# A change to a kernel

A Trainium2 kernel in raw Bass. Each change is traced through the code before it is run; then its result is given, and at the end why.

## The inputs

The reference program's inputs, by name, type and shape:

~~~text
x: float32 [4, 512, 256]
ctx_1024: float32 [4, 512, 256]
mask_SxS2_bk1: bool [512, 512]
L0_xattn_Wq: float32 [256, 256]
L0_xattn_bq: float32 [256]
L0_xattn_Wk: float32 [256, 256]
L0_xattn_bk: float32 [256]
L0_xattn_Wv: float32 [256, 256]
L0_xattn_bv: float32 [256]
L0_xattn_Wo: float32 [256, 256]
L0_xattn_bo: float32 [256]
L0_ffn_W1: float32 [8, 256, 1024]
L0_ffn_b1: float32 [8, 1024]
L0_ffn_W2: float32 [8, 1024, 256]
L0_ffn_b2: float32 [8, 256]
L0_ffn_Wr: float32 [256, 8]
L0_ffn_br: float32 [8]
L1_xattn_wq_w: float32 [256, 1024]
L1_xattn_wq_b: float32 [1024]
L1_xattn_wk_w: float32 [256, 1024]
L1_xattn_wk_b: float32 [1024]
L1_xattn_wv_w: float32 [256, 1024]
L1_xattn_wv_b: float32 [1024]
L1_xattn_mk: float32 [1, 128, 1024]
L1_xattn_mv: float32 [1, 128, 1024]
L1_xattn_wo_w: float32 [1024, 256]
L1_xattn_wo_b: float32 [256]
L1_ffn_qweights: int32 [6, 256, 256]
L1_ffn_scales: float32 [6, 256, 16]
L1_ffn_biases: float32 [6, 256]
L1_ffn_lora_a: float32 [6, 32, 256]
L1_ffn_lora_b: float32 [6, 256, 32]
L1_ffn_ln_gamma: float32 [3, 256]
L1_ffn_ln_beta: float32 [3, 256]
~~~

## The kernel

This version passes the check below. Parts that the changes do not touch are left out, as marked.

~~~python
from contextlib import ExitStack
import concourse.bass as bass
from concourse import mybir
F32 = mybir.dt.float32
F32R = mybir.dt.float32r
BF16 = mybir.dt.bfloat16
I32 = mybir.dt.int32
U32 = mybir.dt.uint32
U8 = mybir.dt.uint8
ALU = mybir.AluOpType
ACT = mybir.ActivationFunctionType
AX = mybir.AxisListType.X
P = 128
B, S, D = 4, 512, 256
# ... lines 15 to 29 left out
KT1 = NT + 1
# ... lines 31 to 36 left out
class Count:
    def __init__(self, sem, per, before=0, first=0):
        self.sem, self.per, self.before, self.first = sem, per, before, first
    def at(self, b, n):
        assert isinstance(b, int) or self.first * self.per + self.before + n > 0
        return b * self.per + (self.before + n)
    def wait(self, eng, b, n):
        at = self.at(b, n)
        if not isinstance(at, int) or at > 0:
            eng.wait_ge(self.sem, at)
    def wait_apart(self, eng, b, n, met, at):
        value = self.at(b, n)
        if not isinstance(value, int):
            value = eng.to_reg(value)
        eng.wait_ge(met, at)
        eng.wait_ge(self.sem, value)
def attention0(nc, x_all, A, held):
    with ExitStack() as ctx:
# ... lines 55 to 101 left out
        MAX2, EARLY2 = ("maximum", "maximum"), ("early", "early")
        SCORE2 = ("score", "score", "bias")
        STEPS = (("query", *SCORE2, *MAX2, "times_v"),
                 ("key", *SCORE2, *MAX2),
                 (*SCORE2, *MAX2, "times_v"),
                 (*SCORE2, *MAX2),
                 (*SCORE2, *MAX2, "times_v"),
                 (*SCORE2, *MAX2),
                 (*SCORE2, "times_v", "turn", *EARLY2),
                 ("sums", *SCORE2, *EARLY2, "rows"))
        N_EARLY = 2 * len(EARLY2)
        PARTS = len(STEPS)
        N_MAX = G0 * NT
        def steps(g, j, ahead):
            for what in STEPS[j]:
                if what in ("query", "key") and (g % 2 or g and not ahead):
# ... lines 118 to 122 left out
                if what in ("maximum", "turn") and g + 1 >= NG0 and not ahead:
# ... lines 124 to 127 left out
        FILLS = {"query": 1, "key": 1, "maximum": 1, "early": 1, "turn": 1, "rows": NT, "sums": 1}
        DVE_FILLS = {"maximum": 1, "early": 1, "rows": NT}
# ... lines 130 to 170 left out
        def _(sp):
# ... lines 172 to 184 left out
            def bring(half, group, n):
                stack, parts = halves[n]
                at = PAIR0 // 2 * (half % 2) + G0 // 2 * group
# ... lines 188 to 192 left out
            def stack(b, half):
                for n in range(2):
                    split_ready.wait(sp, b, 2 * half + n + 1)
                    bring(half, 0, n)
            def stack_last(half):
                for n in range(2):
                    bring(half, 1, n)
# ... lines 200 to 258 left out
        def _(act):
# ... lines 260 to 265 left out
            def project(b, half, n, m):
                split_ready.wait(act, b, 2 * half + n - 1)
                for count in stacked:
                    count.wait(act, b, 16 * 12 * half)
                at = half % 2
# ... lines 271 to 274 left out
            def exps(b, g, j):
                s_full.wait(act, b, PARTS * g + j + 1)
                if g or j >= 4:
                    pv_done.wait(act, b, NT * g + j // 2 - 1)
                act.activation(probs[:, j % 4, :, :], p_s[:, j % 2, :, :], ACT.Exp).then_inc(exp_done.sem, 1)
            def read_output(b, g):
                pv_done.wait(act, b, NT * (g + 1))
                act.activation(o_norm[:, g, :], p_o[:], ACT.Copy).then_inc(o_read.sem, 1)
# ... lines 283 to 290 left out
            def turn(b, ahead):
                fill = Fill()
                for g in range(NG0):
                    for j in range(PARTS):
                        heads = 0
                        for what in steps(g, j, ahead):
                            if what in ("query", "key"):
                                m = fill.bank()
                                m_full.wait(act, b, fill.n)
                                project(b, g // 2 + 1, ("query", "key").index(what), m)
# ... lines 301 to 303 left out
                            elif what == "score":
                                heads += 1
                                if heads == 2:
                                    exps(b, g, j)
                            elif what == "times_v" and j == 0 and g:
                                read_output(b, g - 1)
# ... lines 310 to 312 left out
                read_output(b, NG0 - 1)
# ... lines 314 to 323 left out
        def _(dve):
# ... lines 325 to 355 left out
            def split(b, half, n):
                hi_ready.wait(dve, b, 2 * half + n + 1)
                if n == 0:
                    for count in stacked:
                        count.wait(dve, b, 16 * 12 * half)
                dve.tensor_tensor(lo[:, n, :], full[:, n, :], hi[:, n, :].bitcast(F32),
                                  ALU.subtract).then_inc(split_ready.sem, 1)
            def maximum(b, fill, g, i):
# ... lines 364 to 377 left out
            def normalize(b, fill, g):
                m = fill.bank()
                m_full.wait(dve, b, fill.n)
                dve.tensor_tensor(o_norm[:, g, :], o_norm[:, g, :], m, ALU.mult).then_inc(norm_ready.sem, 1)
            def normalize_last(b, fill, freed):
# ... lines 383 to 386 left out
                m_free.wait(dve, b, freed)
                o_last = o_norm[:, NG0 - 1, :]
                dve.tensor_tensor(o_last, o_last, recip[:], ALU.mult).then_inc(norm_ready.sem, 1)
            def turn(b, ahead):
                fill = Fill()
                freed = 0
                for g in range(NG0):
                    i, early = N_EARLY, 0
                    for j in range(PARTS):
                        for what in steps(g, j, ahead):
                            freed += DVE_FILLS.get(what, 0)
                            if what == "maximum":
                                maximum(b, fill, g + 1, i)
                                i += 1
                            elif what == "early":
                                maximum(b, fill, g + 2, early)
# ... lines 403 to 407 left out
                            elif what == "sums":
                                normalize(b, fill, g - 1)
# ... lines 410 to 419 left out
                normalize_last(b, fill, freed + 1)
# ... lines 421 to 458 left out
            for i in range(N_MAX):
                maximum(-1, fill, NG0, i)
            turn_maxima(-1, fill, NG0)
            for i in range(N_EARLY):
                maximum(-1, fill, NG0 + 1, i)
# ... lines 464 to 468 left out
        def _(pe):
            class Banks(Fill):
                def __init__(self, b, start=0, freed=0):
                    super().__init__(start)
                    self.b, self.freed, self.readers = b, freed, []
                def free(self, count=m_free, n=None):
# ... lines 475 to 477 left out
                    if n is None:
                        self.freed += 1
                        n = self.freed
# ... lines 481 to 491 left out
            def project(b, banks, half, n):
                m = banks.free(hi_ready, 2 * half + n + 1)
                if half == 2:
                    if n == 0:
                        m_free.wait(pe, b, banks.freed)
# ... lines 497 to 499 left out
                at = P * (half % 2)
# ... lines 501 to 512 left out
            def maximum(b, banks, g, i):
# ... lines 514 to 520 left out
            def turn_maxima(b, banks, g):
                m = banks.free(nm_ready, g + 1)
                m_free.wait(pe, b, banks.freed)
# ... lines 524 to 532 left out
            def score(b, g, j, i):
                kt, slot = j // 2, j % 2
                n = PARTS * g + j
                if j == 0 and i == 0:
                    nm_in.wait(pe, b, 16 * (g + 1))
                if n >= 2 and i == 0:
                    exp_done.wait(pe, b, n - 1)
                rows, pair = slice(HALF * i, HALF * (i + 1)), G0 // 2 * g + slot
                pe.matmul(p_s[:, slot, i, :], k_stack[rows, pair, P * kt:P * (kt + 1)], q_stack[rows, pair, :],
                          start=True, stop=False)
            def add_mask(j):
                kt, slot = j // 2, j % 2
                for i, bias in ((0, bias_k), (1, bias_s)):
                    for half in range(2):
                        keys = slice(HALF * half, HALF * (half + 1))
                        rows = keys if i == 0 else slice(HALF * (1 - half), HALF * (2 - half))
                        mm = pe.matmul(p_s[keys, slot, i, :], ident_b[rows, rows], bias[rows, kt, :], start=False, stop=True)
                mm.then_inc(s_full.sem, 1)
            def times_v(b, g, kt):
                exp_done.wait(pe, b, PARTS * g + 2 * kt + 2)
                if kt == 0 and g:
                    o_read.wait(pe, b, g)
                for i in range(G0):
                    h = G0 * g + i
                    mm = pe.matmul(p_o[SLOT * i:SLOT * (i + 1), :], v[:, kt, h, :],
                                   probs[:, (2 * kt + i // 2) % 4, i % 2, :], start=(kt == 0), stop=(kt == NT - 1))
                mm.then_inc(pv_done.sem, 1)
            def turn(b, ahead):
# ... lines 561 to 563 left out
                for g in range(NG0):
                    i, early = N_EARLY, 0
                    for j in range(PARTS):
                        head = 0
                        for what in steps(g, j, ahead):
                            if what in ("query", "key"):
                                project(b, banks, g // 2 + 1, ("query", "key").index(what))
                            elif what == "maximum":
                                maximum(b, banks, g + 1, i)
                                i += 1
                            elif what == "early":
                                maximum(b, banks, g + 2, early)
# ... lines 576 to 578 left out
                            elif what == "score":
                                score(b, g, j, head)
                                head += 1
                            elif what == "bias":
                                add_mask(j)
                            elif what == "times_v" and j:
                                times_v(b, g, j // 2 - 1)
                            elif what == "times_v" and g:
                                times_v(b, g - 1, NT - 1)
# ... lines 588 to 591 left out
                times_v(b, NG0 - 1, NT - 1)
# ... lines 593 to 606 left out
                assert not ahead or (banks.n == m_full.per and banks.freed == m_free.per)
# ... lines 608 to 616 left out
            for i in range(N_MAX):
                maximum(-1, banks, NG0, i)
            turn_maxima(-1, banks, NG0)
            for i in range(N_EARLY):
                maximum(-1, banks, NG0 + 1, i)
# ... lines 622 to 660 left out
def mixture_attention1(nc, x_all, A, held):
    with ExitStack() as ctx:
# ... lines 663 to 686 left out
        probs = sb("probs", [P, KT1, 2, S])
# ... lines 688 to 700 left out
        before = small[:, 0:P]
# ... lines 702 to 725 left out
        first = sb("first", [P, E])
        slot_f = sb("slot_f", [P, N_TILES])
        owner_f = sb("owner_f", [P, TILES])
        b1 = sb("b1", [P, RING, FC])
        ctx_t = held.ctx_t
        xn_t = sb("xn_t", [P, DC, S])
        stats = sb("stats", [P, NT, 6])
        mean_var = sb("mean_var", [P, NT, 2])
        rstd = sb("rstd", [P, NT])
        hi = sb("hi", [P, 2, S], F32R)
        lo = sb("lo", [P, 2, S], F32R)
        mem_hl = sb("mem_hl", [P, 2, PAIRS, MEM], F32R)
        mem_h1 = sb("mem_h1", [ROWS, 2, PAIRS, MEM], F32R)
        mem_v = sb("mem_v", [P, HD])
        max_ctx = sb("max_ctx", [P, 2 * NT])
        max_mem = sb("max_mem", [P, 2 * NT])
        mx = sb("mx", [P, 2 * NT])
        neg_max = sb("neg_max", [2 * NT, P], F32R)
        recip = sb("recip", [P, S])
        p_s = ps("p_s", [P, 2, 2, S])
        M_BANKS = 3
        p_mo = ps("p_mo", [P, M_BANKS + 1, S])
        p_m, p_o = p_mo[:, 0:M_BANKS, :], p_mo[:, M_BANKS, :]
        p_h = p_s[:].rearrange("p a i n -> p (a i) n")
        p_y = p_mo[:, 3, 0:D]
        p_t = p_mo[:, 0, 0:DC * CT].rearrange("p (c n) -> p c n", c=DC)
        p_ht = p_mo[:, 1:3, :].rearrange("p a (c n) -> p (a c) n", n=CT)
        p_l = p_m[:, 1, 0:N_TILES * E].rearrange("p (t e) -> p t e", e=E)
        p_rank, p_rank_sum = p_mo[:, 2, 0:N_TILES * E], p_mo[:, 3, 0:N_TILES * E]
        cleared, e_filled, e_consts, e_loaded = sem("cleared"), sem("e_filled"), sem("e_consts"), sem("e_loaded")
        e_stats_done, e_rstd_ready, e_xn_ready = sem("e_stats_done"), sem("e_rstd_ready"), sem("e_xn_ready")
        e_turned_rows, copied, l_full = sem("e_turned_rows"), sem("copied"), sem("l_full")
        shifted_ready, exps_ready, hot_ready = sem("shifted_ready"), sem("exps_ready"), sem("hot_ready")
        ranked, step_done = sem("ranked"), sem("step_done")
        slots_ready, owner_ready, scattered = sem("slots_ready"), sem("owner_ready"), sem("scattered")
        rows_in, w1_in, w2_in = ([sem(f"{k}_in{r}") for r in range(RING)] for k in ("rows", "w1", "w2"))
        turned, rows_t_ready = sem("turned"), sem("rows_t_ready")
        h_full, h_copied, ht_full = sem("h_full"), sem("h_copied"), sem("ht_full")
# ... lines 764 to 774 stand in the diff
            for what in STEPS[kt]:
                if what == "value" and (p % 2 or p == PAIRS - 2 and not ahead):
                    continue
                if what == "rows" and (p != PAIRS - 4 or not ahead):
                    continue
                if what == "out" and (p != 1 or not behind):
                    continue
                if what == "total" and p == 0 and not behind:
                    continue
                if what == "turn" and p == 0 and not behind:
                    continue
                if not ahead and (what in ("query", "key") and p + BRING >= PAIRS
                                  or what == "maximum" and p + RANK >= PAIRS
                                  or what == "turn" and p + RANK > PAIRS):
                    continue
                yield what
        FILLS = {"query": 1, "key": 1, "maximum": 1, "turn": 1, "value": 1, "rows": ROW_FILLS, "out": 1, "total": 1}
        DVE_FILLS = {"maximum": 1, "value": 1, "rows": ROW_FILLS, "out": 1, "total": 1}
        def fills(kinds, last_p=PAIRS - 1, last_kt=KT1 - 1):
            return sum(kinds.get(w, 0) for p in range(last_p + 1) for kt in range(KT1)
                       if p < last_p or kt <= last_kt for w in steps(p, kt, True, True))
        BEFORE = ROW_FILLS + 2 * BRING + 2 + RANK * (PER_MAX + 1)
        DVE_BEFORE = ROW_FILLS + 2 + RANK * PER_MAX
        PER = fills(FILLS)
        FIRST, DVE_FIRST = NT + 2, NT + 1
        BASE, DVE_BASE = BEFORE - FIRST, DVE_BEFORE - DVE_FIRST
        assert PER % M_BANKS == 0
        loaded, filled_s, prep = sem("loaded"), sem("filled"), sem("prep")
        k_first, q_first = ([sem(f"{k}_first{p}") for p in range(BRING)] for k in "kq")
        mem_in = sem("mem_in")
        ctx_in = Count(sem("ctx_in"), 16, first=1)
        stats_done = Count(sem("stats_done"), 3, first=1)
        rstd_ready = Count(sem("rstd_ready"), 1, first=1)
        xn_ready = Count(sem("xn_ready"), 1, first=1)
        biased = Count(sem("biased"), 1, first=1)
        m_full = Count(sem("m_full"), PER, BASE, first=1)
        m_free = Count(sem("m_free"), fills(DVE_FILLS), DVE_BASE, first=1)
        scaled = sem("scaled")
        hi_ready = Count(sem("hi_ready"), 2 * PAIRS, first=1)
# ... lines 814 to 818 left out
        s_full = Count(sem("s_full"), KT1 * PAIRS, first=1)
        exp_done = Count(sem("exp_done"), KT1 * PAIRS, first=1)
        pv_done = Count(sem("pv_done"), KT1 * PAIRS, first=1)
# ... lines 822 to 824 left out
        OPENING = (("key", 0), ("values", 0), ("key", 1), ("values", 1), ("key", 2), ("rows", 0), ("query", 0), ("query", 1),
                   ("maxima", 0), ("query", 2), ("maxima", 1))
# ... lines 827 to 842 left out
        def _(sp):
# ... lines 844 to 879 left out
            for dst, part in zip(key_halves(mem_hl, lambda half, i: half[:, i].rearrange("p a n -> p (a n)")),
# ... lines 881 to 895 left out
            def stack_key(p, n, landed):
                s = 2 * (p % HELD)
                for dst, part in zip(key_halves(k_hl, lambda half, i: half[:, s + i, :]),
# ... lines 899 to 913 left out
            def turn(b, ahead, behind):
                for p in range(PAIRS):
                    if ahead or p + BRING < PAIRS:
                        stack(b, p + BRING, p or behind)
# ... lines 918 to 942 left out
        def _(pool):
# ... lines 944 to 986 left out
            def add_tile(b, p, kt):
                if kt > 1:
                    tile_added.wait(pool, b, NT * p + kt - 1)
                pv_done.wait(pool, b, KT1 * p + kt + 1)
                pool.tensor_tensor(probs[:, kt], probs[:, kt - 1], probs[:, kt], ALU.add)\
                    .then_inc(tile_added.sem, 1)
            def turn(b, ahead):
                for p in range(PAIRS):
# ... lines 995 to 1000 left out
                    for kt in range(1, KT1):
# ... lines 1002 to 1018 left out
        def _(act):
            for u in range(B):
                act.wait_ge(e_turned_rows, u + 1)
                if u >= 2:
                    act.wait_ge(l_full, u - 1)
                for c in range(DC):
                    last = act.activation(e_xn_t[:, u % 2, c, :], p_h[:, 2 * (u % 2) + c, :], ACT.Copy)
                last.then_inc(copied, 1)
            act.wait_ge(shifted_ready, 1)
            act.activation(e_exps[:], shifted[:], ACT.Exp).then_inc(exps_ready, 1)
            for n in range(TILES):
                for c in range(FC):
                    if c % (FC // HALVES) == 0:
                        act.wait_ge(ht_full, HALVES * n + c // (FC // HALVES) + 1)
                    if c == 0:
                        act.wait_ge(w2_in[n % RING], 48 * (n // RING + 1))
                    act.activation(hidden[:, n % 2, c, :], p_ht[:, c, :], ACT.Gelu, bias=b1[:, n % RING, c:c + 1])\
                       .then_inc(h_ready, 1)
            act.wait_ge(h_used, TILES)
            def project(b, p, n, m):
                split_ready.wait(act, b, 2 * p + n - 1)
                stacked.wait(act, b, 16 * (QUERY_PARTS + KEY_PARTS) * p)
                if isinstance(b, int) and b == 0 and p == BRING:
                    for landed in q_first:
                        act.wait_ge(landed, 16 * QUERY_PARTS)
                    for landed in k_first:
                        act.wait_ge(landed, 16 * KEY_PARTS)
                act.activation(hi[:, n, :], m, ACT.Identity, bias=bqk[:, n, p % PAIRS:p % PAIRS + 1])\
                   .then_inc(hi_ready.sem, 1)
            def exps(b, p, kt, total):
                s_full.wait(act, b, KT1 * p + kt + 1)
                if kt < NT:
                    tile_added.wait(act, b, NT * (p - 1) + kt + 1)
                elif total:
                    m_full.wait(act, b, total)
                act.activation(probs[:, kt, :, :], p_s[:, (KT1 * p + kt) % 2, :, :], ACT.Exp).then_inc(exp_done.sem, 1)
            def read_output(b, p):
                pv_done.wait(act, b, KT1 * (p + 1))
                norm_ready.wait(act, b, p - 1)
                act.activation(o_raw[:, p % 2, :], p_o[:], ACT.Copy).then_inc(o_read.sem, 1)
            def turn(b, ahead, behind):
# ... lines 1060 to 1067 stand in the diff
                                m_full.wait(act, b, fill.n)
                                project(b, p + BRING, ("query", "key").index(what), m)
                            elif what in FILLS:
                                for _ in range(FILLS[what]):
                                    fill.bank()
# ... lines 1073 to 1083 stand in the diff
                if freed:
                    act.wait_ge(*freed)
                m = fill.bank()
                m_full.wait(act, -1, fill.n)
                act.activation(hi[:, at, :], m, ACT.Identity, bias=bqk[:, n, p:p + 1]).then_inc(hi_ready.sem, 1)
            act.wait_ge(held.loaded, held.LOADS)
            act.wait_ge(bqk_ready, 1)
            act.wait_ge(mem_in, 16 * KEY_PARTS)
            fill = Fill(PER - BASE)
            for what, p in OPENING:
                if what == "key":
                    open_project(1, p, KEY_AT[p], KEY_BEHIND[p])
                elif what == "query":
                    open_project(0, p, QUERY_AT[p], QUERY_BEHIND[p])
                else:
                    for _ in range(OPENING_FILLS[what]):
                        fill.bank()
            turn(0, True, False)
            with act.Fori(1, B - 1) as b:
                turn(b, True, True)
            turn(B - 1, False, True)
        @block.vector
        def _(dve):
            def measure(u):
                for t in range(NT * u, NT * (u + 1)):
                    last = dve.bn_stats(e_stats[:, t, :], x_all[:, t, :])
                last.then_inc(e_stats_done, 1)
                dve.wait_ge(e_stats_done, 3 * u + 1)
                for t in range(NT * u, NT * (u + 1)):
                    last = dve.bn_aggr(e_mean_var[:, t, :], e_stats[:, t, :])
                last.then_inc(e_stats_done, 1)
                dve.wait_ge(e_stats_done, 3 * u + 2)
                dve.tensor_scalar(e_rstd[:, NT * u:NT * (u + 1)], e_mean_var[:, NT * u:NT * (u + 1), 1], EPS, None,
                                  ALU.add).then_inc(e_stats_done, 1)
            def scale_rows(u):
                dve.wait_ge(e_rstd_ready, u + 1)
                for t in range(NT * u, NT * (u + 1)):
                    last = dve.tensor_scalar(xn_all[:, t, :], x_all[:, t, :], e_mean_var[:, t, 0:1], e_rstd[:, t:t + 1],
# ... lines 1122 to 1183 left out
            def copy_hidden(n):
                for half in range(HALVES):
                    dve.wait_ge(h_full, HALVES * n + half + 1)
                    dve.tensor_copy(h_rows[:, n % 2, S * half:S * (half + 1)], p_h[:, HALVES * (n % 2) + half, :])\
# ... lines 1188 to 1232 left out
            def values(b, fill, group, half):
# ... lines 1234 to 1236 left out
                dve.tensor_tensor(v[:, group % 2, 2 * half:2 * half + 2, :], m.rearrange("p (t d) -> p t d", t=2),
                                  cols.unsqueeze(1).broadcast_to([P, 2, 2 * P]), ALU.add).then_inc(m_free.sem, 1)
            def split(b, p, n, m):
# ... lines 1240 to 1242 left out
                if isinstance(b, int) and b == 0 and p == BRING:
# ... lines 1244 to 1250 left out
            def maximum(b, fill, i):
                m = fill.bank()
                m_full.wait(dve, b, fill.n)
                head, t = i % 2, i // 2
                if t < NT:
                    dve.tensor_reduce(max_ctx[:, NT * head + t:NT * head + t + 1], m, AX, ALU.max)\
                       .then_inc(m_free.sem, 1)
                else:
                    dve.tensor_reduce(max_mem[:, NT * head:NT * (head + 1)],
# ... lines 1260 to 1270 left out
            def normalize(b, p, m, n, freed):
                norm_ready.wait(dve, b, p)
                m_full.wait(dve, b, n)
                dve.reciprocal(recip[:], m).then_inc(m_free.sem, 1)
                m_free.wait(dve, b, freed)
                o_read.wait(dve, b, p + 1)
                dve.tensor_tensor(o_norm[:, p % PAIRS, :], o_raw[:, p % 2, :], recip[:], ALU.mult).then_inc(norm_ready.sem, 1)
            def add_output(b, fill, t, back):
                m = fill.bank()
                if t == 0:
                    biased.wait(dve, b, 1 - back)
                m_full.wait(dve, b, fill.n)
                xb = x_all[:, bass.ds((b - back) * NT, NT), :]
                dve.tensor_tensor(xb[:, t, :], xb[:, t, :], m[:, 0:D], ALU.add).then_inc(m_free.sem, 1)
# ... lines 1285 to 1287 left out
                for t in rows:
                    last = dve.bn_stats(e_stats[:, t, :], x_all[:, t, :])
                last.then_inc(f_stats_done, 1)
                dve.wait_ge(f_stats_done, 3 * u + 1)
                for t in rows:
                    last = dve.bn_aggr(e_mean_var[:, t, :], e_stats[:, t, :])
                last.then_inc(f_stats_done, 1)
                dve.wait_ge(f_stats_done, 3 * u + 2)
                dve.tensor_scalar(e_rstd[:, NT * u:NT * (u + 1)], e_mean_var[:, NT * u:NT * (u + 1), 1], EPS, None,
                                  ALU.add).then_inc(f_stats_done, 1)
            def dequantize():
                dve.wait_ge(held.ffn_in, held.FFN_LOADS)
                for lin in range(NLIN):
                    dve.tensor_scalar(held.steps[:, lin], held.quant[:, lin], 1.0 / 7.5, -1.0, ALU.mult, ALU.add)\
                       .then_inc(f_scaled, 1)
                for lin in range(NLIN):
                    dve.wait_ge(f_scaled, lin + 1)
                    dve.tensor_tensor(held.scale[:, lin], held.steps[:, lin], held.scale[:, lin], ALU.mult)\
                       .then_inc(f_ready, 1)
            def add_lora(b, fill, lin):
                m = fill.bank()
                m_full.wait(dve, b, fill.n)
                dve.wait_ge(f_ready, lin + 1)
                w = held.scale[:, lin]
                dve.tensor_tensor(w, w, m.rearrange("p (c d) -> p c d", c=DC), ALU.add).then_inc(m_free.sem, 1)
            def scale_first():
                dve.wait_ge(f_rstd, 1)
                rows = ctx_t[:].rearrange("p c (t d) -> p (c t) d", d=D)
                for t in range(NT):
                    dve.tensor_scalar(rows[:, t, :], x_all[:, t, :], e_mean_var[:, t, 0:1], e_rstd[:, t:t + 1],
                                      ALU.subtract, ALU.mult)
            def add_last_output(b, t):
                if t == 0:
                    biased.wait(dve, b, 1)
                dve.wait_ge(last_out, t + 1)
                xb = x_all[:, NT * b + t, :]
                dve.tensor_tensor(xb, xb, p_h[:, t, 0:D], ALU.add)
            def turn(b, ahead, behind):
# ... lines 1326 to 1342 stand in the diff
                                if i == PER_MAX:
                                    join_maxima(b, freed)
                            elif what == "turn":
                                turn_maxima(b, fill, p + RANK - 1)
                            elif what == "value":
                                values(b, fill, p // 2 + 1, half)
                                half += 1
                            elif what == "rows":
                                turned_rows(b, fill)
                            elif what in ("query", "key"):
                                split(b, p + BRING, ("query", "key").index(what), fill.bank())
                        if not ahead and (p, kt) == (PAIRS - 2, 0):
                            dequantize()
                    if ahead and p == PAIRS - 6:
                        begin_norm(b)
                    if ahead and p == PAIRS - 5:
                        end_norm(b)
                    if not ahead and 2 <= p < 2 + B - 1:
                        measure_ahead(b, p - 2)
                if not ahead:
                    m = fill.bank()
                    normalize(b, PAIRS - 1, m, fill.n, freed + 1)
                    for lin in range(NLIN):
                        if lin == 2:
                            scale_first()
                        add_lora(b, fill, lin)
                    for t in range(NT):
                        add_last_output(b, t)
            def open_split(n, p, at, order, freed):
                if freed:
                    dve.wait_ge(*freed)
                m = fill.bank()
                hi_ready.wait(dve, -1, 2 * PAIRS + order + 1)
                dve.scalar_tensor_tensor(out=lo[:, at, :], in0=m, scalar=bqk[:, n, p:p + 1],
                                         in1=hi[:, at, :].bitcast(F32), op0=ALU.add, op1=ALU.subtract)\
                   .then_inc(split_ready.sem, 1)
            dve.wait_ge(mem_in, 16 * KEY_PARTS)
            fill = Fill(PER - BASE)
            for what, p in OPENING:
                if what == "key":
# ... lines 1383 to 1391 left out
                elif what == "query":
# ... lines 1393 to 1399 left out
                else:
                    for i in range(PER_MAX):
                        maximum(-1, fill, i)
# ... lines 1403 to 1409 left out
        def _(pe):
# ... lines 1411 to 1445 left out
            def first_product(n):
# ... lines 1447 to 1450 left out
                for half in range(HALVES):
                    for k in range(DC):
                        mm = pe.matmul(p_h[:, HALVES * (n % 2) + half, :], rows_t[:, n % 2, k, :],
                                       w1[:, n % RING, k, S * half:S * (half + 1)], start=(k == 0), stop=(k == DC - 1))
# ... lines 1455 to 1484 left out
            class Banks(Fill):
                def __init__(self, b, start=0, freed=0, readers=()):
                    super().__init__(start)
                    self.b, self.freed, self.readers = b, freed, list(readers)
                def free(self, count=m_free, n=None):
# ... lines 1490 to 1492 left out
                    if n is None:
                        self.freed += 1
                        n = self.freed
# ... lines 1496 to 1509 left out
            def project(b, banks, p, n):
                m = banks.free(split_ready, 2 * p + n + 1)
                if p == PAIRS:
                    if n == 0:
                        m_free.wait(pe, b, banks.freed)
# ... lines 1515 to 1519 left out
                    mm = pe.matmul(m, w[:, c, at:at + P], src[:, c, :], start=(c == 0), stop=(c == DC - 1))
                done(mm)
            def values(b, banks, group, half):
                m = banks.free()
                at = 2 * P * (group % 4)
                for i in range(2):
                    t = 2 * half + i
                    for c in range(DC):
                        mm = pe.matmul(m[:, 2 * P * i:2 * P * (i + 1)], ctx_t[:, c, P * t:P * (t + 1)],
                                       wv[:, c, at:at + 2 * P], start=(c == 0), stop=(c == DC - 1))
                done(mm)
            def maximum(b, banks, p, i, first=None):
                head, t = i % 2, i // 2
                s = 2 * (p % HELD) + head
                rows = slice(DK * head, DK * (head + 1))
                m = banks.free()
                if i == 0:
                    if not isinstance(b, int) or b >= 0:
                        stacked.wait(pe, b, 16 * (QUERY_PARTS + KEY_PARTS) * (p + 1))
                if i == 0 and isinstance(b, int) and (b < 0 or b == 0 and p == RANK):
                    pe.wait_ge(k_first[p % PAIRS], 16 * KEY_PARTS)
                    pe.wait_ge(q_first[p % PAIRS], 16 * QUERY_PARTS)
                if t < NT:
                    done(pe.matmul(m, q_hh[rows, s, P * t:P * (t + 1)], k_hl[rows, s, :], start=True, stop=True))
                elif head == 0:
                    return m
                else:
                    for t in range(NT):
                        for out, i in ((first, 0), (m, 1)):
                            mm = pe.matmul(out[:, MEM * t:MEM * (t + 1)], q_hh[DK * i:DK * (i + 1), s + i - 1, P * t:P * (t + 1)],
                                           mem_hl[DK * i:DK * (i + 1), i, p % PAIRS, :], start=True, stop=True)
                            if t == NT - 1:
                                done(mm)
            def turn_maxima(b, banks, p):
                m = banks.free(nm_ready, p + 1)
                mx_ready.wait(pe, b, p + 1)
                done(pe.transpose(m[0:2 * NT, 0:P], mx[:], ident[:]))
            def score(b, p, kt, i):
                n = KT1 * p + kt
                if kt == 0 and i == 0:
                    nm_in.wait(pe, b, 16 * (p + 1))
                if n >= 2 and i == 0:
                    exp_done.wait(pe, b, n - 1)
                s = 2 * (p % HELD) + i
                if kt < NT:
                    first, second = (t[:, s, P * kt:P * (kt + 1)] for t in (k_hl, k_h1))
                else:
                    first, second = (t[:, i, p, :] for t in (mem_hl, mem_h1))
                pe.matmul(p_s[:, n % 2, i, :], first, q_hh[:, s, :], start=True, stop=False)
                mm = pe.matmul(p_s[:, n % 2, i, :], second, q_lm[:, s, :], start=False, stop=True)
                if i == 1:
                    mm.then_inc(s_full.sem, 1)
            def times_v(b, p, kt):
                exp_done.wait(pe, b, KT1 * p + kt + 1)
                if kt == 0:
                    o_read.wait(pe, b, p)
                for i in range(2):
                    if kt < NT:
                        vh = v[:, p // 2 % 2, kt, P * (p % 2) + DK * i:P * (p % 2) + DK * (i + 1)]
                    else:
                        vh = mem_v[:, P * (p % PAIRS) + DK * i:P * (p % PAIRS) + DK * (i + 1)]
                    mm = pe.matmul(p_o[DK * i:DK * (i + 1), :], vh, probs[:, kt, i, :],
                                   start=(kt == 0), stop=(kt == KT1 - 1))
                mm.then_inc(pv_done.sem, 1)
            def total(b, banks, p):
                m = banks.free()
                tile_added.wait(pe, b, NT * (p + 1))
                for i in range(2):
                    mm = pe.matmul(m[DK * i:DK * (i + 1), :], ones[:, 0:DK], probs[:, NT, i, :], start=True, stop=True)
                done(mm)
            def project_out(b, banks, t):
                m = banks.free()
                if t == 0:
                    norm_ready.wait(pe, b, 0)
                for p in range(PAIRS):
                    mm = pe.matmul(m[:, 0:D], o_norm[:, p, P * t:P * (t + 1)], wo[:, p, :],
                                   start=(p == 0), stop=(p == PAIRS - 1))
                done(mm)
            def lora(banks, lin):
                m = banks.free()
                rows = slice(LR * (lin // 2), LR * (lin // 2 + 1))
                for c in range(DC):
                    mm = pe.matmul(m[:, D * c:D * (c + 1)], held.lora[rows, 0, lin % 2, P * c:P * (c + 1)],
                                   held.lora[rows, 1, lin % 2, :], start=True, stop=True)
                done(mm)
            def project_last(b, t, pairs):
                for p in pairs:
                    if t == 0 and p == 0:
                        norm_ready.wait(pe, b, PAIRS - 2)
                    if t == 0 and p == PAIRS - 2 or p == PAIRS - 1:
                        norm_ready.wait(pe, b, p + 1)
                    mm = pe.matmul(p_h[:, t, 0:D], o_norm[:, p, P * t:P * (t + 1)], wo[:, p, :],
                                   start=(p == 0), stop=(p == PAIRS - 1))
                if PAIRS - 1 in pairs:
                    mm.then_inc(last_out, 1)
            def turn(b, ahead, behind):
                if behind:
                    banks = Banks(b, readers=((m_free, -2), (m_free, -1), (m_free, 0)))
                else:
# ... lines 1619 to 1628 stand in the diff
                            elif what == "maximum":
                                first = maximum(b, banks, p + RANK, i, first)
                                i += 1
# ... lines 1632 to 1650 stand in the diff
                    times_v(b, PAIRS - 1, KT1 - 1)
                    for t in range(2):
                        project_last(b, t, range(PAIRS - 1))
                    total(b, banks, PAIRS - 1)
                    pe.wait_ge(held.ffn_in, held.FFN_LOADS)
                    for lin in range(2):
                        lora(banks, lin)
                    for t in range(2, NT):
                        project_last(b, t, range(PAIRS - 1))
                    for lin in range(2, NLIN):
                        lora(banks, lin)
                    for t in range(NT):
                        project_last(b, t, (PAIRS - 1,))
                assert not ahead or (banks.n == m_full.per and banks.freed == m_free.per)
            def open_project(n, p, order):
                m = banks.free(split_ready, 2 * PAIRS + order + 1)
                w, src = ((wq, xn_t), (wk, ctx_t))[n]
                for c in range(DC):
                    mm = pe.matmul(m, w[:, c, P * p:P * (p + 1)], src[:, c, :], start=(c == 0), stop=(c == DC - 1))
                done(mm)
            pe.wait_ge(held.loaded, held.LOADS)
            pe.wait_ge(mem_in, 16 * KEY_PARTS)
            pe.wait_ge(scaled, 1)
            ctx_in.wait(pe, -1, 16 + 16)
            banks = Banks(-1, m_full.per - BASE, m_free.per - DVE_BASE)
            for what, p in OPENING:
                if what == "key":
                    open_project(1, p, p)
                elif what == "values":
                    values(-1, banks, 4, p)
                elif what == "rows":
                    turn_rows(-1, banks)
                elif what == "query":
                    if p == 0:
                        m_free.wait(pe, -1, banks.freed)
                    open_project(0, p, BRING + p)
                else:
                    first = None
                    for i in range(PER_MAX):
                        first = maximum(-1, banks, PAIRS + p, i, first)
# ... lines 1691 to 1696 left out
def feed_forward1(nc, x_all, A, held):
    with ExitStack() as ctx:
# ... lines 1699 to 1720 left out
        FIRSTS, SECONDS = ([(blk, second, u) for blk, u in RUNS] for second in range(2))
        STEPS = FIRSTS[:B] + SECONDS[:2]
        for n in range(B, len(RUNS)):
            STEPS += [FIRSTS[n], SECONDS[n - 2]]
        STEPS += SECONDS[-2:]
        def step_at(blk, second, u):
            return STEPS.index((blk, second, u))
# ... lines 1728 to 1767 left out
        def _(act):
            act.wait_ge(loaded, LOADS)
            for k, (blk, second, u) in enumerate(STEPS):
# ... lines 1771 to 1779 left out
        def _(dve):
# ... lines 1781 to 1821 left out
            for k, (blk, second, u) in enumerate(STEPS):
# ... lines 1823 to 1830 left out
        def _(pe):
            def turn(k):
                blk, second, u = STEPS[k]
# ... lines 1834 to 1847 left out
            def linear(k):
                blk, second, u = STEPS[k]
# ... lines 1850 to 1859 left out
            for k in range(len(STEPS)):
                if k + 1 < len(STEPS):
# ... lines 1862 to 1941 left out
~~~

## The check

Each version is built for the chip and then run in the instruction-level simulator with its race detector on. The run must end, and the outputs must be finite and agree with the reference within bounds. A version can fail by a data race, a semaphore race, a deadlock, NaN or inf, wrong values, a read of memory that it has not written, or a refusal by the build. The simulator fills memory that was never written with NaN and refuses most reads of bytes that still belong to an earlier tile.

## Change 1, to the kernel above

~~~diff
--- before.py
+++ after.py
@@ -764,11 +764,12 @@
         h_ready, h_used, y_ready, y_stored = sem("h_ready"), sem("h_used"), sem("y_ready"), sem("y_stored")
         gathered = [sem(f"gathered{u}") for u in range(B)]
         combined = sem("combined")
-        STEPS = (("query", "score", "score", "turn", "key", "times_v"),
-                 ("out", "score", "score", "maximum", "maximum", "maximum", "times_v", "value"),
-                 ("out", "score", "score", "maximum", "maximum", "maximum", "times_v", "value"),
-                 ("out", "score", "score", "maximum", "maximum", "times_v", "rows"),
-                 ("out", "score", "maximum", "maximum", "total", "score", "times_v"))
+        SCORE, MAX3, OUT2 = ("score", "score"), ("maximum",) * 3, ("out", "out")
+        STEPS = (("query", *SCORE, *SCORE, "turn", "key", "times_v"),
+                 (*MAX3, *OUT2, "value", *SCORE, *SCORE, *MAX3, "times_v", "times_v", "maximum", "maximum"),
+                 ("value",),
+                 (*OUT2, "rows"),
+                 ("total", *SCORE, "maximum", "maximum", "times_v", "times_v"))
         ROW_FILLS = 2
         PER_MAX = 2 * (NT + 1)
         def steps(p, kt, ahead, behind):
@@ -1060,8 +1061,8 @@
                 fill = Fill(0 if behind else FIRST)
                 for p in range(PAIRS):
                     total = None
+                    n_score = n_v = 0
                     for kt in range(KT1):
-                        heads = 0
                         for what in steps(p, kt, ahead, behind):
                             if what in ("query", "key"):
                                 m = fill.bank()
@@ -1073,11 +1074,13 @@
                                 if what == "total":
                                     total = fill.n
                             elif what == "score":
-                                heads += 1
-                                if heads == 2:
-                                    exps(b, p, kt, total)
-                            elif what == "times_v" and kt == 0 and (p or behind):
-                                read_output(b, p - 1)
+                                n_score += 1
+                                if n_score % 2 == 0:
+                                    exps(b, p, n_score // 2 - 1, total)
+                            elif what == "times_v":
+                                if n_v == 0 and (p or behind):
+                                    read_output(b, p - 1)
+                                n_v += 1
                 if not ahead:
                     read_output(b, PAIRS - 1)
             def open_project(n, p, at, freed):
@@ -1326,17 +1329,16 @@
                 fill = Fill(0 if behind else FIRST)
                 freed = 0 if behind else DVE_FIRST
                 for p in range(PAIRS):
-                    i = half = 0
+                    i = half = n_out = 0
                     for kt in range(KT1):
                         for what in steps(p, kt, ahead, behind):
                             freed += DVE_FILLS.get(what, 0)
-                            if what == "times_v" and kt == 4 and (p or behind):
-                                normalize(b, p - 1, *total)
-                            elif what == "total":
+                            if what == "total":
                                 m = fill.bank()
-                                total = m, fill.n, freed
+                                normalize(b, p - 1, m, fill.n, freed)
                             elif what == "out":
-                                add_output(b, fill, kt - 1, 1)
+                                add_output(b, fill, n_out, 1)
+                                n_out += 1
                             elif what == "maximum":
                                 maximum(b, fill, i)
                                 i += 1
@@ -1619,10 +1621,9 @@
                     nm_ready.wait(pe, b, RANK)
                     banks = Banks(b, FIRST, DVE_FIRST, ((m_free, DVE_FIRST - 1), (m_free, DVE_FIRST), (nm_ready, RANK)))
                 for p in range(PAIRS):
-                    i = half = 0
+                    i = half = n_score = n_v = n_out = 0
                     first = None
                     for kt in range(KT1):
-                        head = 0
                         for what in steps(p, kt, ahead, behind):
                             if what in ("query", "key"):
                                 project(b, banks, p + BRING, ("query", "key").index(what))
@@ -1632,19 +1633,22 @@
                             elif what == "turn":
                                 turn_maxima(b, banks, p + RANK - 1)
                             elif what == "score":
-                                score(b, p, kt, head)
-                                head += 1
-                            elif what == "times_v" and kt:
-                                times_v(b, p, kt - 1)
-                            elif what == "times_v" and (p or behind):
-                                times_v(b, p - 1, KT1 - 1)
+                                score(b, p, n_score // 2, n_score % 2)
+                                n_score += 1
+                            elif what == "times_v":
+                                if n_v:
+                                    times_v(b, p, n_v - 1)
+                                elif p or behind:
+                                    times_v(b, p - 1, KT1 - 1)
+                                n_v += 1
                             elif what == "value":
                                 values(b, banks, p // 2 + 1, half)
                                 half += 1
                             elif what == "total":
                                 total(b, banks, p - 1)
                             elif what == "out":
-                                project_out(b, banks, kt - 1)
+                                project_out(b, banks, n_out)
+                                n_out += 1
                             elif what == "rows":
                                 turn_rows(b, banks)
                 if not ahead:
~~~

### Trace

1. Hunks in order.
- STEPS: same kinds per pair, regrouped over the five kt entries. It drives the p_m banks, p_s slots, `m_full`, `m_free`.
- ACT turn: `heads` per kt becomes `n_score` per pair. `exps` takes `n_score // 2 - 1`, and `read_output` goes at the first times_v.
- DVE turn: `n_out` is the row index, and `normalize` moves from the last times_v to `total`. This touches recip, o_norm, `norm_ready`.
- PE turn: counters `n_score`, `n_v`, `n_out` reset per pair.
- PE body: score, times_v and project_out are indexed by those counters. This touches p_s, p_o, v, probs, o_norm.

2. Counts. Old per pair: 10 scores, 5 times_v, 10 maxima, 4 outs, 2 values, 1 each of query, key, turn, total, rows. New: scores 4+4+2 = 10; times_v 1+2+2 = 5; maxima 3+3+2+2 = 10; outs 2+2; values 1+1; the others once. PER and the `m_free` per are therefore unchanged. The first turn skips turn and total at p=0 and four outs at p=1: 6 fills and 5 DVE frees, equal to `FIRST, DVE_FIRST = NT + 2, NT + 1` with NT = 4. The skips depend on p and kind only, so regrouping leaves the end assertion satisfied.

3. PE order for a middle pair p: query, S0, S1, turn, key, V(p-1,4), max 0-2, out 0-1, value, S2, S3, max 3-5, V0, V1, max 6-7, value, out 2-3, rows, total(p-1), S4, max 8-9, V2, V3. Kinds that `steps` filters drop out.

4. Is any p_s slot overwritten early? `exp_done.wait(pe, b, n - 1)` is inside score. For p=1: S0 n=5 waits 4 (n=3 read), S1 n=6 waits 5, S2 n=7 waits 6, S3 n=8 waits 7, S4 n=9 waits 8. Every slot was read two tiles earlier. At p=0 of turn 0, n=0 and 1 need no wait. The slot comes from n, not from the entry, and ACT uses `(KT1 * p + kt) % 2` with the same counter. Closed.

5. Can issuing two scores ahead block ACT? For pair p, ACT runs query project, E0, E1, key project, read_output(p-1), E2, E3, E4. E0, E1, E2 wait for add_tile 1, 2, 3 of p-1, which need V(p-1,1), V(p-1,2), V(p-1,3), all issued by the end of p-1. E3 waits for add 4, which needs V(p-1,4), issued before S2. E4 waits for `m_full` at total, which PE issues before S4. E1 now precedes the key project, yet depends on nothing from key or turn. V0 needs `o_read` p, given by read_output after V(p-1,4) through `pv_done` 5p. No cycle among these.

6. Is `total` on ACT set before E4? Entry 4 is ("total", *SCORE, ...), so the assignment precedes the tenth score. At p=0 of turn 0 it stays None, and probs[4] has no earlier user in that turn. For other pairs total(p-1) waits for `tile_added` 4p, hence for add 4 and V(p-1,4), so these two readers of probs[4], and total itself, have ended before E4 writes.

7. times_v indices. Turn 0, p=0: n_v=0 does nothing and becomes 1, then V0, V1, V2, V3. Pair 1: V(0,4), then V0 to V3. Last pair: V0 to V3, and the tail issues V(PAIRS-1, 4). `pv_done` increments follow 5p+kt order, as Pool's add_tile expects. Accumulation in p_o starts at kt=0 and stops at kt=4, with no other p_o group between.

8. Does the early E1 damage probs[1]? Add 2 of p-1 read probs[1] as its in0 and follows V(p-1,2), hence V(p-1,1) on PE; the Trainium skill's TensorE page says matmuls complete in program order. E1 waits for add 2. Closed by `NT * (p - 1) + kt + 1`.

9. Are the mem maxima adjacent? For i=8 `maximum` returns m without `done`; i=9 writes both banks and signals both. A fill between would shift `m_full`. Fills 8 and 9 are the last two of entry 4 with nothing between; 0-7 are ordinary. `first` is passed along from 8 to 9. `join_maxima` runs at i == 10 with freed including both.

10. Bank readers across turns. `readers=((m_free, -2), (m_free, -1), (m_free, 0))` says that the last three fills are freed by m_free. Old: max, max, total. New: total, max, max. All are DVE kinds, so the list still fits; at turn 0 the opening ends unchanged.

11. normalize at `total`. `freed += DVE_FILLS` runs first, so freed counts this reciprocal. At p=1 of turn 0: start 5; pair 0 adds 10 maxima and 2 values to reach 17; pair 1 to total adds 8 maxima (value skipped as odd, outs skipped), then total: 26. The DVE increments on `m_free` also reach 26 at the reciprocal, so the wait for recip is exact. `o_read.wait(dve, b, p + 1)` with argument p-1 needs p, supplied at n_v == 0. `norm_ready.wait` keeps the last recip reader ahead of the overwrite. Old readers of the tuple `total` on DVE are gone; the tail uses m and fill.n.

12. o_norm against out. normalize(-1) occurs at p=0, and outs at p=1 wait for `norm_ready` 0, so all pairs are ready. normalize(0) writes o_norm[0] at p=1's total, after add_output 0 to 3 have each waited for `m_full`, so project_out has finished reading. Rows are t = 0,1,2,3, each once; `biased` is waited at t == 0.

13. v halves. values at even p replace the group of p-2 and p-1. V(p-1,3) precedes them on PE, and V(p-1,4) reads mem_v. DVE waits for the value fill's `m_full`, later than those reads. The new group is first read in pair p+2, after many m_free waits.

14. Last turn aliasing. project_last t=0,1 hits p_s slot 0; n=5*PAIRS-2 and -1 are the final tiles. With PAIRS even these are slots 0 and 1, and V(PAIRS-1,4) waits for the last exp first. Safe for either slot.

15. Unprinted: Pool's extra work, SP's stack waits, and uses of `fills(kinds, last_p, last_kt)`. The last value stays in entry 2, rows stays last in entry 3, and query and key stay in entry 0, so a count cut at such an entry still contains the same kind. Nothing printed contradicts them.

16. No operand shape or buffer changes, so space and legality stand. The riskiest new access is E1 and E3 issued close behind their scores into probs still shared with Pool; `tile_added.wait(act, b, NT * (p - 1) + kt + 1)` closes it. The remaining doubt lies only in unprinted waits. The forecast is a pass.

Verdict before the run: it passes the check (chance of passing: 86 in 100).

### Result

The version failed with a data race.

~~~text
PsumBankConflict: PSUM bank conflict (core 0): PE WRITE(a1_p_s) and the earlier Activation READ(a1_p_s) both use PSUM bank 2, partitions 0-31, and nothing orders them: the earlier instruction is Activation instruction #463 and engine PE is only synchronized with Activation instructions through #462.
Prior Instruction I-5273 : ACT Activation wait:S[a1_m_full]>=150 out=[dt.float32@a1_probs_set+4096:[[5120, 128], [1, 1024]]] in=[dt.float32@a1_p_s_set+1024:[[2048, 128], [1, 1024]], 0, 1, 0] func=ActivationFunctionType.Exp  update:S[a1_exp_done]++1
Current Instruction I-9622 :  PE Matmult out=[dt.float32@a1_p_s_set+1024:[[2048, 128], [1, 512]]] in=[dt.float32r@a1_q_hh_set:[[4096, 128], [1, 512]], dt.float32r@a1_k_hl_set+128:[[4096, 128], [1, 128]]] start_tensor_calc=True stop_tensor_calc=False tile_size=(128, 128) tile_position=(0, 0) 
~~~

## Trying a fix

The message: PE writes `p_s` slot 1 (`+1024`) with keys at `k_hl+128`, so `kt` is 1; Activation #463 is the Exp into `probs+4096`, tile 4 of the pair before, and PE knows only #462. For `p` above 0, `score` waits for `exp_done` n - 1, which covers it. At `p` = 0, n = 1 and `if n >= 2 and i == 0:` skips the wait. Formerly `times_v(b, p - 1, KT1 - 1)` preceded that score and waited for this Exp; the new first entry, `*SCORE, *SCORE`, puts it behind. Step 4 considers n = 1 only in turn 0. The repair must wait for `b * per + 0` in later turns; the guard is the place, since moving `times_v` would undo the regrouping. Tile 0 is covered by V3's wait of `per - 1`; the first attention keeps its old order.

~~~diff
--- before.py
+++ after.py
@@ -1561,5 +1561,5 @@
                 if kt == 0 and i == 0:
                     nm_in.wait(pe, b, 16 * (p + 1))
-                if n >= 2 and i == 0:
+                if n and i == 0:
                     exp_done.wait(pe, b, n - 1)
                 s = 2 * (p % HELD) + i
~~~

At n = 1 the wait becomes `b * per`: nothing in turn 0, where `Count.wait` skips a zero, and the previous turn's last Exp afterwards. The assertion in `at` holds because `first` is 1. That Exp needs only the last scores, which carry `s_full`, and the `total` fill, both issued earlier by PE, so no cycle arises. No fill or increment changes. The remaining risk is a later fault in left-out Pool or SP waits. Chance of passing: 85 in 100.

The patched version passed the check.

The run confirms that the widened guard orders the access named, and no fault behind it shows; the patched version was not run on a chip. It cures the fault: tile 1 now waits for the slot's last reader, which the hardware needs too, and both early scores stay. The forecast's "needs only" is too narrow: that Exp also stands behind ACT's earlier work, such as the `tile_added` waits of the tiles before it.

## Why change 1 failed

The guard `n >= 2` tests an index that restarts each turn, so at n = 1 of a later turn it skips the wait for a reader in the turn before; before the change the wait inside `times_v` protected the line, at b's base count. That follows from the code. A chip could be harmed: the Trainium skill's PSUM page says that two engines on one bank and quadrant at once raise PSUM_COLLISION, with mostly wrong data for a reader, and the matmul could overwrite unread scores.

The trace in hindsight. Step 4 went wrong. Its "At p=0 of turn 0, n=0 and 1 need no wait" is true, but it called the slots closed for every turn after running only p=1 and turn 0. The start of a turn with b of 1 or more was not tried, although `n >= 2` tests the index within the turn and not the running count. Step 3's own order, with V(p-1,4) after S1, would have shown that the cover was gone.

Step 7 called the moved times_v correct by index and did not ask which later matmuls its `exp_done` wait had been covering. Step 16 ranked E1 and E3 into probs as riskiest, the wrong side of the exchange, and its claim that doubt lay only in unprinted waits was false. The counts in steps 2 and 11 (6, 5, 17, 26) recount correctly.

To carry over. When a reordering moves work ahead of an instruction that waits, check what that wait had also covered, and run each `n >= k` guard at the first indices of a later loop turn, where the buffer's last user belongs to the turn before.
